# A change to a kernel

A Trainium2 kernel in Tile for eight cores. Each change is traced through the code before it is run; then its result is given, and at the end why.

## The inputs

From the reference program:

~~~python
kernel_name = 'mk_conv_preact_d4_conv_nchw16_r4_77368a'
~~~

The reference program's inputs, by name, type and shape, before any split over the cores:

~~~text
x: bfloat16 [8, 16, 128, 128]
L0_conv_w_experts: bfloat16 [3, 16, 16, 3, 3]
L0_conv_bias: bfloat16 [16]
L0_conv_fc_w: bfloat16 [3, 16]
L0_conv_fc_b: bfloat16 [3]
L1_conv_weight: bfloat16 [16, 1, 3, 3]
L3_conv_w1: bfloat16 [64, 128]
L3_conv_w2: bfloat16 [64, 64]
L3_conv_w3: bfloat16 [64, 64]
L3_conv_w4: bfloat16 [64, 64]
L3_conv_w5: bfloat16 [64, 64]
~~~

## The kernel

This version passes the check below.

~~~python
from contextlib import ExitStack
import numpy as np
import concourse.bass as bass
from concourse import mybir
from concourse.libnrt import PhysicalAddress, get_dma_mask_from_physical, logical_to_physical_core_id
from concourse.mybir import AluOpType as A, ActivationFunctionType as F
BF = mybir.dt.bfloat16
F32 = mybir.dt.float32
WP = 132
def input_shard_spec():
    return {"x": (("core_a", "core_b", "hbm"), None, None, None)}
def _bf16(a):
    return np.ascontiguousarray(a.astype(mybir.dt.np(BF)))
def _consts():
    p = np.arange(128)
    j, c = p // 16, p % 16
    same_c = (c[:, None] == c[None, :]).astype(np.float32)
    gm = ((c[:, None] // 2) == (c[None, :] // 2)).astype(np.float32) / 16.0
    dj = j[:, None] - j[None, :]
    ident = np.eye(128, dtype=np.float32)
    pz = np.arange(96)
    tz, cz, gz = pz // 48, (pz % 48) // 3, pz % 3
    ph = np.zeros((128, 96), np.float32)
    ph[cz, pz] = 1.0
    mk = np.zeros((128, 3, 8), np.float32)
    for dy in range(3):
        for jp in range(8):
            mk[:, dy, jp] = (j == jp + dy - 1)
    dc = (c[:, None] == np.arange(16)[None, :]).astype(np.float32)
    mh = np.zeros((128, 128), np.float32)
    mh[pz, np.where(tz == 1, 7, 0) * 16 + cz] = 1.0
    sel = np.zeros((128, 16), np.float32)
    row = np.arange(64)
    sel[row, (row // 32) * 8 + row % 8] = 1.0
    gs = (p[:, None] // 8 == np.arange(16)[None, :]).astype(np.float32)
    biga = np.concatenate([ident, gm, ph, same_c], 1)
    big = np.concatenate([mh, same_c * (dj >= 0), same_c * (dj <= 0), mk.reshape(128, 24), dc, sel, gs], 1)
    rd = np.zeros((16, 8, 128), np.float32)
    rb = np.zeros((16, 8, 128), np.float32)
    rh = np.zeros((16, 6, 96), np.float32)
    for d in range(8):
        rd[c, d, p] = (j == d)
        rb[c, d, p] = np.abs(j - d) <= 1
    for t in range(2):
        for g in range(3):
            rh[cz, 3 * t + g, pz] = (tz == t) & (gz == g)
    small = np.concatenate([rd.reshape(16, -1), rh.reshape(16, -1), rb.reshape(16, -1)], 1)
    h = np.arange(128)
    cnt1 = np.minimum(h + 8, 127) - np.maximum(h - 8, 0) + 1
    hh = 8 * np.arange(16)[None, :] + j[:, None]
    cnt = cnt1[hh][:, :, None] * cnt1[None, None, :] / 289.0 - 1.0
    return dict(biga=_bf16(biga), big=_bf16(big), small=_bf16(small), cnt=_bf16(cnt.reshape(128, 2048)))
def _flat(t):
    return t.rearrange("p a b -> p (a b)")
def _shift3(ap, off, n):
    f = _flat(ap)
    return bass.AP(f.tensor, f.offset + off, [list(f.ap[0]), [1, 3], [1, n]])
def kernel(tc, ins, outs):
    nc = tc.nc
    POOLQ = (3,)
    order = (
        "P00 V000 P40 V001 V400 P50 V401 M00D1 E001 M40D1 P10 V50D E401 P30 V100 V101 M50D1 M10D1 E501 P41 "
        "V30D E101 P01 M30D1 P20 V41A V01D E301 M41D1 P51 M01G1 V20D E411 P11 V51A M20D1 P42 V11D P31 E201 "
        "M51D1 P21 M11G1 V31D V42A P70 E511 M42D1 V21D E421 P52 M31G1 V700 P60 E012 M21D1 V52D P12 V701 V60D "
        "M52G1 E211 P02 V12D E311 P32 V02A M60D2 P43 V32D M12G1 E521 P22 M02D1 E602 P53 V43D P61 V53D M32G1 "
        "V22A P71 V61D E022 P13 M22G1 V71D E321 P03 E432 V13D M61D2 F20 E221 V03D P33 E612 O20 P23 V33D P62 "
        "E032 V23D F00 V62A P72 O00 E232 M62D1 V72D F10 E621 M72D1 P63 O10 E721 P73 V63D V73A E631 F30 E731 "
        "F40 O30 O40 "
    )
    cdata = _consts()
    K = {k: nc.inline_tensor(v, name="k_" + k) for k, v in cdata.items()}
    out = outs[0]
    xi = ins["x"][0]
    V, S, T, G, Q = nc.vector, nc.scalar, nc.tensor, nc.gpsimd, nc.sync
    with (
        tc.sbuf_pool(name="cst", bufs=1) as cp,
        tc.sbuf_pool(name="act", bufs=1) as ap,
        tc.sbuf_pool(name="sm", bufs=1) as sp,
        tc.sbuf_pool(name="mlp", bufs=3) as mp,
        tc.manual_schedule(),
        ExitStack() as late,
        ExitStack() as front,
    ):
        def cst(name, shape, dt=BF):
            return cp.tile(shape, dt, name="c_" + name)
        def small(name, n=1, dt=F32):
            return sp.tile([128, n], dt, name=name)
        XR = ap.tile([128, 16, 128], BF, name="XR")
        X0 = ap.tile([128, 16, WP], BF, name="X0")
        ZS = ap.tile([32, 16, WP], BF, name="ZS")
        ZX = ap.tile([96, 16, WP], BF, name="ZX")
        E0 = cst("e0", [16, 3, 16, 9])
        CA = cst("ca", [128, cdata["biga"].shape[1]])
        C16 = cst("c16", [16, cdata["small"].shape[1]])
        CB = cst("cb", [128, cdata["big"].shape[1]])
        SW = cst("sw", [16, 13])
        fcb = cst("fcb", [128, 3])
        w1n = cst("w1n", [64, 128])
        WN = [cst(f"wn{l}", [64, 2, 64]) for l in (2, 3, 4)]
        w5n = cst("w5n", [64, 2, 64])
        CNT = cst("cnt", [128, 16, 128])
        Q.dma_start(out=XR[:], in_=xi.rearrange("c (r j) w -> j c r w", j=8))
        w_e = ins["L0_conv_w_experts"]
        Q.dma_start(out=E0[:], in_=w_e[:, :, :, :, :].rearrange("n o c a b -> c n o (a b)"))
        Q.dma_start(out=C16[:], in_=K["small"][:, :])
        Q.dma_start(out=CA[:], in_=K["biga"][:, :])
        warm = small("warm", 2)
        V.memset(warm[:], 0.0)
        S.activation(warm[:, 0:1], warm[:, 1:2], F.Exp)
        xr = xi.rearrange("c (r j) w -> c r j w", j=8)
        Q.dma_start(out=CB[:], in_=K["big"][:, :])
        G.dma_start(out=SW[:, 0:3], in_=ins["L0_conv_fc_w"][:, :].rearrange("n c -> c n"))
        G.dma_start(out=SW[:, 3:4], in_=ins["L0_conv_bias"][:, None])
        G.dma_start(out=SW[:, 4:13], in_=ins["L1_conv_weight"][:, :, :, :].rearrange("c one a b -> c (one a b)"))
        G.dma_start(out=fcb[:], in_=ins["L0_conv_fc_b"][None, :].broadcast_to([128, 3]))
        G.dma_start(out=ZS[0:16, 1:16, 2:130], in_=xr[:, 0:15, 7, :])
        G.dma_start(out=ZS[16:32, 0:15, 2:130], in_=xr[:, 1:16, 0, :])
        G.dma_start(out=ZS[0:16, 0:1, 2:130], in_=xi[:, 1:2, :])
        G.dma_start(out=ZS[16:32, 15:16, 2:130], in_=xi[:, 126:127, :])
        Q.dma_start(out=w1n[:], in_=ins["L3_conv_w1"][:, :])
        for wn, l in zip(WN, (2, 3, 4)):
            Q.dma_start(out=wn[:], in_=ins[f"L3_conv_w{l}"][:, :].unsqueeze(1).broadcast_to([64, 2, 64]))
        Q.dma_start(out=w5n[:], in_=ins["L3_conv_w5"][:, :].unsqueeze(1).broadcast_to([64, 2, 64]))
        Q.dma_start(out=CNT[:], in_=K["cnt"][:, :].rearrange("p (r w) -> p r w", r=16))
        def cut(t, pos, n):
            pos[0] += n
            return t[:, pos[0] - n:pos[0]]
        pa_, pb_ = [0], [0]
        ID, gmb, phb, SC = cut(CA, pa_, 128), cut(CA, pa_, 128), cut(CA, pa_, 96), cut(CA, pa_, 128)
        MHL, VP, VN = cut(CB, pb_, 128), cut(CB, pb_, 128), cut(CB, pb_, 128)
        MK = cut(CB, pb_, 24).rearrange("p (a b) -> p a b", a=3)
        DC, SEL, GS = cut(CB, pb_, 16), cut(CB, pb_, 16), cut(CB, pb_, 16)
        VB = (VP, SC, VN)
        RD = C16[:, 0:1024].rearrange("c (d p) -> c d p", d=8)
        RH = C16[:, 1024:1600].rearrange("c (d p) -> c d p", d=6)
        RB = C16[:, 1600:2624].rearrange("c (d p) -> c d p", d=8)
        HZ = cst("hz", [128, 640])
        V.memset(HZ[:], 0.0)
        mhalf = small("mhalf", 2)
        V.memset(mhalf[:, 0:1], -0.5)
        V.memset(mhalf[:, 1:2], 0.5)
        one = small("one")
        V.memset(one[:], 1.0)
        ones = cst("ones", [128, 128], F32)
        V.memset(ones[:], 1.0)
        onec = cst("onec", [128, 1])
        V.memset(onec[:], 1.0)
        EPS = small("EPS", 2)
        V.memset(EPS[:, 0:1], 0.0)
        V.memset(EPS[:, 1:2], 1e-5)
        Y = ap.tile([128, 16, WP], BF, name="Y")
        ZY = ap.tile([96, 16, WP], BF, name="ZY")
        X1 = ap.tile([128, 16, 128], BF, name="X1")
        X2 = ap.tile([128, 18, 144], BF, name="X2")
        H = ap.tile([128, 18, 128], BF, name="H")
        XN = ap.tile([128, 16, WP], BF, name="XN")
        H3 = ap.tile([128, 18, 128], BF, name="H3")
        WH0 = cst("wh0", [96, 8, 16])
        WF = cst("wf", [128, 2, 5, 128], F32)
        WS = cst("ws", [128, 2, 5, 128])
        W5 = cst("w5", [128, 2, 32])
        V.memset(ZS[:, :, 0:2], 0.0)
        V.memset(ZS[:, :, 130:132], 0.0)
        V.memset(WH0[:], 0.0)
        V.memset(Y[:, :, 0:2], 0.0)
        V.memset(Y[:, :, 130:132], 0.0)
        V.memset(ZY[:], 0.0)
        V.memset(X2[:, :, 0:8], 0.0)
        V.memset(X2[:, :, 136:144], 0.0)
        V.memset(X2[:, 0:18:17, 8:136], 0.0)
        V.memset(H[:, 0:18:17, :], 0.0)
        V.memset(XN[:, :, 0:2], 0.0)
        V.memset(XN[:, :, 130:132], 0.0)
        V.memset(WF[:, :, 4, :], 0.0)
        V.memset(W5[:], 0.0)
        W45 = cst("w45", [128, 2, 2, 64])
        V.memset(W45[:], 0.0)
        if True:
            pr = front.enter_context(tc.psum_pool(name="pr", bufs=6))
            pa = front.enter_context(tc.psum_pool(name="pa", bufs=1))
            SMP = pa.tile([128, 512], F32, name="SMP")
            SM, PW = SMP[:, 0:128], SMP[:, 128:512]
            DUM = pa.tile([128, 512], F32, name="DUM")
            def acc_tile():
                return pr.tile([128, 512], F32, name="acc")
            def heat(n, w=384):
                for _ in range(n):
                    T.matmul(DUM[:, 0:w], HZ[:, 0:128], HZ[:, 128:128 + w], start=True, stop=True)
            def rows(q):
                return slice(4 * q, 4 * q + 4)
            def stat_pre(bn, mm, bias=None, both=None):
                V.bn_aggr(mm[:], bn[:].rearrange("p a b -> p (a b)"))
                if both is not None:
                    V.tensor_tensor(mm[:], mm[:], both, A.add)
                if bias is not None:
                    V.tensor_scalar(mm[:, 0:1], mm[:, 0:1], bias, None, A.add)
                V.scalar_tensor_tensor(mm[:, 1:2], mm[:, 0:1], mm[:, 0:1], mm[:, 1:2], A.mult, A.add)
            def variance(ve, ms):
                V.scalar_tensor_tensor(ve[:], ms[:, 0:1], ms[:, 0:1], ms[:, 1:2], A.mult, A.subtract, reverse1=True)
            def stat_post(ps, tag):
                ms, ve = small("ms" + tag, 2), small("ve" + tag)
                V.tensor_tensor(ms[:], ps, EPS[:], A.add)
                variance(ve, ms)
                return ms, ve
            def power(ve, tag, k=0):
                rs = small("rs" + tag)
                G.tensor_tensor(rs[:], ve[:], mhalf[:, k:k + 1], A.pow)
                return rs
            ME = cst("me", [128, 3, 3, 8, 16])
            MH = cst("mh", [96, 3, 2, 16])
            EV = E0[:].rearrange("c n o d -> c n d o")
            pj = [acc_tile() for b in range(4)]
            def expand(jp):
                dys = [dy for dy in range(3) if 0 <= jp + dy - 1 < 8]
                o_ap = pj[jp // 3][:, (jp % 3) * 144:(jp % 3) * 144 + 144]
                for i, dy in enumerate(dys):
                    T.matmul(o_ap, RD[:, jp + dy - 1, :], EV[:, :, dy * 3:dy * 3 + 3, :],
                             start=(i == 0), stop=(i == len(dys) - 1))
            def me_copy(b):
                n = min(3, 8 - 3 * b)
                S.copy(ME[:, :, :, 3 * b:3 * b + n, :].rearrange("p n d j o -> p (n d) j o"),
                       pj[b][:, :144 * n].rearrange("p (j m o) -> p m j o", j=n, o=16))
            def x0_copy(q):
                S.copy(X0[:, rows(q), 2:130], XR[:, rows(q), :])
            bn0 = sp.tile([128, 3, 6], F32, name="bn0")
            for q in range(3):
                V.bn_stats(bn0[:, q, :], _flat(XR[:, 4 * q:min(4 * q + 4, 11), :]))
            SA = small("SA", 2)
            junk5 = mp.tile([128, 5, 128], BF, name="junk5")
            junk = mp.tile([128, 512], BF, name="junk")
            S.activation(X0[:, 11:16, 2:130], XR[:, 11:16, :], F.Copy, accum_out=SA[:, 0:1])
            S.activation(_flat(junk5[:]), _flat(XR[:, 11:16, :]), F.Square, accum_out=SA[:, 1:2])
            GMF = cst("gmf", [128, 224], F32)
            GM, PH = GMF[:, 0:128], GMF[0:16, 128:224]
            GK, GM75 = cst("gk", [128, 128], F32), cst("gm75", [128, 128], F32)
            S.mul(GK[:], CA[:, 128:256], 1.0 / 2048.0)
            S.mul(GM75[:], CA[:, 128:256], 0.6875)
            S.copy(GMF[:], CA[:, 128:352])
            heat(22)
            for jp in range(4):
                expand(jp)
            T.matmul(SM[:, 0:2], GK[:], SA[:], start=True, stop=False)
            mm0, mt = small("mm0", 2), small("mt")
            stat_pre(bn0, mm0)
            T.matmul(SM[:, 0:2], GM75[:], mm0[:], start=False, stop=True)
            for jp in range(4, 6):
                expand(jp)
            T.matmul(pj[3][:, 96:109], SC[0:16, :], SW[:], start=True, stop=True)
            for jp in range(6, 8):
                expand(jp)
            fcs = small("fcs", 6)
            me_copy(0)
            S.mul(fcs[:, 3:6], fcb[:], 1.0 / 128.0)
            S.mul(fcs[:, 0:3], pj[3][:, 96:99], 0.125)
            wrep = small("wrep", 13)
            S.copy(wrep[:], pj[3][:, 96:109])
            me_copy(1)
            ac = [acc_tile() for q in range(5)]
            PART = [(4 * q, 4) for q in range(3)] + [(12, 2), (14, 2)]
            def part(t, q, off=0, w=128):
                r0, n = PART[q]
                return t[:, r0:r0 + n, off:off + w]
            def acc0(q):
                return ac[q][:, 0:128 * PART[q][1]]
            def id0(q):
                T.matmul(acc0(q), ID, part(XR, q), start=True, stop=False)
            id0(0)
            for t in range(2):
                for g in range(3):
                    T.matmul(pj[3][0:96, 48 * t:48 * t + 48], RH[:, 3 * t + g, :], EV[:, :, 6 * t + g, :],
                             start=(g == 0), stop=(g == 2))
            T.matmul(pj[3][:, 128:192], w1n[:], CA[0:64, 0:64], start=True, stop=True)
            me_copy(2)
            G.tensor_copy(X0[:, :, 1:2], XR[:, :, 1:2])
            G.tensor_copy(X0[:, :, 130:131], XR[:, :, 126:127])
            G.tensor_copy(ZS[:, :, 1:2], ZS[:, :, 3:4])
            G.tensor_copy(ZS[:, :, 130:131], ZS[:, :, 128:129])
            Q.dma_start(out=_flat(ZX[:])[:, 1:2111], in_=_shift3(ZS[:], 0, 2110))
            V.tensor_scalar(mt[:], SA[:, 0:1], 1.0 / 2048.0, None, A.mult)
            V.scalar_tensor_tensor(mt[:], mm0[:, 0:1], 0.6875, mt[:], A.mult, A.add)
            V.tensor_copy(X0[:, rows(0), 2:130], XR[:, rows(0), :])
            ms0, ve0 = stat_post(SM[:, 0:2], "0")
            w1T = cst("w1T", [128, 64])
            S.copy(w1T[:], pj[3][:, 128:192])
            S.copy(MH[:].rearrange("p n t o -> p t n o"), pj[3][0:96, 0:96].rearrange("p (t n o) -> p t n o", t=2, n=3))
            rs0 = power(ve0, "0")
            GR = [(0, 1), (2, 3), (4, 5), (6,), (7,)]
            box = [ap.tile([128, 4, 4 * len(g), 128], BF, name=f"box{i}") for i, g in enumerate(GR)]
            own = nc.partition_id(engines=[mybir.EngineType.Pool, mybir.EngineType.SP])
            cc = late.enter_context(tc.collective(replica_groups=[list(range(8))], shared_outs=[b[:] for b in box], sems=10))
            cc.wait_entry_barrier(synchronizes=[])
            pool_ = small("pool_")
            V.tensor_tensor(pool_[:], mt[:], ms0[:, 0:1], A.subtract)
            fp = small("fp", 3)
            V.tensor_scalar(fp[:], fcs[:, 0:3], pool_[:], None, A.mult)
            ex = small("ex", 4)
            V.tensor_copy(ex[:, 3:4], ms0[:, 0:1])
            mb = small("mb", 2, BF)
            V.tensor_copy(mb[:, 0:1], ms0[:, 0:1])
            b0 = wrep[:, 3:4]
            fr = small("fr", 3)
            V.scalar_tensor_tensor(fr[:], fp[:], rs0[:], fcs[:, 3:6], A.mult, A.add)
            V.tensor_copy(X0[:, rows(1), 2:130], XR[:, rows(1), :])
            lg = SM[:, 16:19]
            T.matmul(lg, ones[:], fr[:], start=True, stop=True)
            id0(1)
            id0(2)
            heat(2)
            id0(3)
            id0(4)
            heat(1)
            nm = small("nm")
            V.tensor_reduce(nm[:], lg, mybir.AxisListType.X, A.max, negate=True)
            smx = small("smx")
            S.activation(ex[:, 0:3], lg, F.Exp, bias=nm[:], accum_out=smx[:])
            S.copy(X0[:, 8:11, 2:130], XR[:, 8:11, :])
            V.reciprocal(smx[:], smx[:])
            V.tensor_scalar(ex[:, 0:3], ex[:, 0:3], smx[:], rs0[:], A.mult, A.mult)
            T.matmul(SM[0:96, 24:28], PH, ex[0:16, :], start=True, stop=True)
            for t in range(2):
                for g in range(3):
                    T.matmul(DUM[0:96, 480:481], RH[:, 3 * t + g, :], SW[:, 4 + 6 * t + g:5 + 6 * t + g],
                             start=(t + g == 0), stop=(t + g == 3))
            T.matmul(DUM[0:16, 384:448], GS, w1T[:], start=True, stop=True)
            w1hf = small("w1hf")
            w1b = sp.tile([16, 64], BF, name="w1b")
            S.copy(w1b[:], DUM[0:16, 384:448])
            S.copy(w1hf[0:96, :], DUM[0:96, 480:481])
            W0 = cst("w0", [128, 3, 128])
            exh = sp.tile([96, 4], F32, name="exh")
            def mix(n, dst, src, e):
                if n == 0:
                    V.tensor_scalar(dst, src, e[:, 0:1], None, A.mult)
                else:
                    V.scalar_tensor_tensor(dst, src, e[:, n:n + 1], dst, A.mult, A.add)
            def mix_dx(n, a, b):
                mix(n, _flat(W0[:, a:b, :]), ME[:, n, a:b].rearrange("p d j o -> p (d j o)"), ex)
            mix_dx(0, 0, 1)
            mix_dx(0, 1, 3)
            mix_dx(1, 0, 1)
            mix_dx(2, 0, 1)
            V.tensor_copy(exh[:], SM[0:96, 24:28])
            mix_dx(1, 1, 3)
            mix(0, WH0[:, 0:8:7, :], MH[:, 0], exh)
            mix_dx(2, 1, 3)
            mix(1, WH0[:, 0:8:7, :], MH[:, 1], exh)
            V.tensor_copy(mb[0:96, 1:2], exh[:, 3:4])
            mix(2, WH0[:, 0:8:7, :], MH[:, 2], exh)
            WHf = _flat(WH0[:])
            bn1 = sp.tile([128, 5, 6], F32, name="bn1")
            BE = small("BE")
            bias0 = BE[:, 0:1]
            def main0(q, dx):
                for i in dx:
                    T.matmul(acc0(q), W0[:, i, :], part(X0, q, 1 + i), start=False, stop=False)
            def halo0(q):
                T.matmul(acc0(q), WHf, part(ZX, q, 2), start=False, stop=True)
            def stat0(q):
                V.bn_stats(bn1[:, q, :], acc0(q))
            for q in range(5):
                main0(q, (0,))
            main0(0, (1, 2))
            halo0(0)
            for i in range(3):
                T.matmul(SM[:, 32:33], W0[:, i, :], mb[:, 0:1], start=(i == 0), stop=False)
            T.matmul(SM[:, 32:33], WHf, mb[0:96, 1:2], start=False, stop=True)
            for q in range(1, 5):
                main0(q, (1, 2))
                halo0(q)
            V.scalar_tensor_tensor(bias0, SM[:, 32:33], -1.0, b0, A.mult, A.add)
            for q in range(5):
                stat0(q)
            ORD = (0, 2, 1, 3, 4, 6, 5, 7)
            pA, pC = acc_tile(), acc_tile()
            for d in range(8):
                T.matmul(pA[:, 64 * d:64 * d + 64], RB[:, ORD[d], :], w1b[:], start=True, stop=True)
            for d in range(8):
                T.matmul(pC[:, 64 * d:64 * d + 64], RD[:, ORD[d], :], w1b[:], start=True, stop=True)
            for i in range(3):
                T.matmul(PW[:, 128 + 64 * i:192 + 64 * i], _flat(WN[i][:]), CA[0:64, 0:64], start=True, stop=True)
            T.matmul(PW[:, 320:336], _flat(w5n[:]), SEL[0:64, :], start=True, stop=True)
            for q in range(5):
                S.activation(part(X1, q).rearrange("p r w -> p (r w)"), acc0(q), F.Identity, bias=bias0)
            E1 = cst("e1", [128, 3, 8], F32)
            e1t = cst("e1t", [128, 3, 8], F32)
            w1s = wrep[:, 4:13].rearrange("p (a b) -> p a b", a=3)
            for dy in range(3):
                tgt = E1 if dy == 0 else e1t
                G.tensor_tensor(tgt[:], MK[:, dy].unsqueeze(1).broadcast_to([128, 3, 8]),
                                w1s[:, dy].unsqueeze(2).broadcast_to([128, 3, 8]), A.mult)
                if dy:
                    G.tensor_tensor(E1[:], E1[:], e1t[:], A.add)
            W1u = cst("w1u", [128, 24, 16])
            G.tensor_tensor(W1u[:], _flat(E1[:]).unsqueeze(2).broadcast_to([128, 24, 16]),
                            DC.unsqueeze(1).broadcast_to([128, 24, 16]), A.mult)
            ac = [acc_tile() for q in range(4)]
            def res1(q):
                T.matmul(ac[q][:], ID, X1[:, rows(q), :], start=True, stop=False)
            res1(0)
            res1(1)
            mm1 = small("mm1", 2)
            stat_pre(bn1, mm1, bias0)
            T.matmul(SM[:, 40:42], GM, mm1[:], start=True, stop=True)
            res1(2)
            res1(3)
            ms1, ve1 = stat_post(SM[:, 40:42], "1")
            rs1 = power(ve1, "1")
            heat(5)
            for q in (0, 1, 3):
                S.activation(Y[:, rows(q), 2:130], X1[:, rows(q), :], F.Abs, scale=-1.0, bias=ms1[:, 0:1])
            ta = mp.tile([128, 4, 128], BF, name="ta")
            V.tensor_scalar(ta[:], X1[:, rows(2), :], ms1[:, 0:1], None, A.subtract)
            W1 = cst("w1", [128, 3, 128])
            V.tensor_scalar(_flat(W1[:]), _flat(W1u[:]), rs1[:], None, A.mult)
            V.scalar_tensor_tensor(Y[:, rows(2), 2:130], ta[:], -1.0, ta[:], A.mult, A.max)
            ZYf = _flat(ZY[:])
            def top(e, r0, n):
                e.dma_start(out=ZYf[0:48, r0 * WP + 1:(r0 + n) * WP - 1], in_=_shift3(Y[112:128], (r0 - 1) * WP, n * WP - 2))
            def bot(e, r0, n):
                e.dma_start(out=ZYf[48:96, r0 * WP + 1:(r0 + n) * WP - 1], in_=_shift3(Y[0:16], (r0 + 1) * WP, n * WP - 2))
            top(Q, 1, 7)
            bot(G, 0, 7)
            top(Q, 8, 8)
            bot(G, 7, 8)
            S.copy(WF[:, :, 0:4:2, :], pA[:].rearrange("p (u k f) -> p u k f", u=2, k=2))
            def main1(q, dx=(0, 1, 2)):
                for i in dx:
                    T.matmul(ac[q][:], W1[:, i, :], Y[:, rows(q), 1 + i:129 + i], start=False, stop=False)
            def halo1(q):
                T.matmul(ac[q][:], W1H[:], ZY[:, rows(q), 2:130], start=False, stop=True)
            main1(0)
            T.matmul(SM[0:96, 48:49], PH, rs1[0:16, :], start=True, stop=True)
            rsh = sp.tile([96, 1], F32, name="rsh")
            V.tensor_copy(rsh[:], SM[0:96, 48:49])
            W1H = cst("w1hl", [96, 128])
            V.tensor_scalar(W1H[:], MHL[0:96, :], w1hf[0:96, :], rsh[:], A.mult, A.mult)
            main1(1)
            main1(2)
            halo1(0)
            main1(3, (0,))
            halo1(1)
            halo1(2)
            main1(3, (1, 2))
            halo1(3)
            S.mul(WF[:, :, 1:4:2, :], pC[:].rearrange("p (u k f) -> p u k f", u=2, k=2), -1.0)
            S.copy(WF[:, 0, 4, 0:64], pC[:, 448:512])
            S.copy(WF[:, 1, 4, 64:128], pC[:, 0:64])
            WT = []
            for i in range(3):
                pt = PW[:, 128 + 64 * i:192 + 64 * i]
                wt = cst(f"wt{i}", [128, 2, 64])
                S.copy(wt[:, 0, :], pt)
                S.mul(wt[:, 1, :], pt, -1.0)
                WT.append(wt)
            p5 = PW[:, 320:336]
            for k in range(2):
                for sg in range(2):
                    S.mul(W5[64 * k:64 * k + 64, sg, 16 * k:16 * k + 16], p5[64 * k:64 * k + 64, :], (0.025, -0.025)[sg])
            SQ = small("SQ", 10)
            V.memset(SQ[:, 8:9], 0.0)
            V.memset(SQ[:, 9:10], 2048.0 * 1e-5)
            s2, s16 = {}, {}
            for q in range(4):
                s2[q] = cst(f"s2{q}", [128, 4, 144])
            def x2(q):
                return X2[:, 1 + 4 * q:5 + 4 * q, :]
            def add2(e, q):
                e.tensor_tensor(s2[q][:, :, 0:142], x2(q)[:, :, 0:142], x2(q)[:, :, 1:143], A.add)
            def evac2(q):
                S.activation(x2(q)[:, :, 8:136], ac[q][:].rearrange("p (a b) -> p a b", a=4), F.Identity,
                             accum_out=SQ[:, 2 * q:2 * q + 1])
            def square(q):
                S.activation(junk[:], ac[q][:], F.Square, accum_out=SQ[:, 2 * q + 1:2 * q + 2])
            CL = small("CL", 4)
            for i in range(3):
                for hf in range(2):
                    T.matmul(PW[64 * hf:64 * hf + 64, 336 + i:337 + i], WT[i][0:64, 1, :], onec[0:64, :], start=True, stop=True)
            for i in range(4):
                T.matmul(PW[32 * i:32 * i + 32, 339:340], W5[:, 1, :], onec[:], start=True, stop=True, tile_position=(0, 32 * i))
            p45 = PW[:, 340:372].rearrange("p (s o) -> p s o", s=2)
            T.matmul(p45, WN[2][:].rearrange("p a b -> p (a b)"), W5[0:64, :, 0:16], start=True, stop=True)
            for q in range(4):
                evac2(q)
            S.copy(CL[:], PW[:, 336:340])
            for q in range(4):
                square(q)
            CLH = small("CLH", 2, BF)
            S.copy(CLH[:, 0:1], CL[:, 2:3])
            S.activation(CLH[:, 1:2], CLH[:, 0:1], F.Identity, scale=-1.0, bias=CL[:, 2:3])
            for k in range(2):
                for b in range(2):
                    o = 32 * k + 16 * b
                    S.copy(W45[64 * k:64 * k + 64, :, b, o:o + 16], p45[64 * k:64 * k + 64])
            ncl3 = small("ncl3")
            S.mul(ncl3[:], CL[:, 2:3], -1.0)
            av = [acc_tile() for q in range(4)]
            WH17 = (0,)
            def x17(q):
                V.tensor_tensor(H[:, 1 + 4 * q:5 + 4 * q, :], H[:, 1 + 4 * q:5 + 4 * q, :], x2(q)[:, :, 16:144], A.add)
            def xpart(q, i, lo, start=False):
                o = av[q][:].rearrange("p (r w) -> p r w", r=4)[:, lo:4, :]
                T.matmul(o, VB[i], X2[:, 4 * q + i + lo:4 * q + i + 4, 16:144], start=start, stop=False)
            def xsum(q):
                for i in (1, 2, 0):
                    xpart(q, i, 1 if q == 1 and i == 0 else 0, start=(i == 1))
            def vsum(q, part=(0, 1, 2)):
                for i in part:
                    T.matmul(av[q][:], VB[i], H[:, 4 * q + i:4 * q + i + 4, :], start=(q in WH17 and i == 0), stop=False)
                if q == 0:
                    xpart(0, 2, 3)
            def wide(q, k, st={}):
                if k == 0:
                    st[q] = mp.tile([128, 4, 144], BF, name="s4"), mp.tile([128, 4, 144], BF, name="s8")
                a4, a8 = st[q]
                if k == 0:
                    V.tensor_tensor(a4[:, :, 0:140], s2[q][:, :, 0:140], s2[q][:, :, 2:142], A.add)
                elif k == 1:
                    V.tensor_tensor(a8[:, :, 0:136], a4[:, :, 0:136], a4[:, :, 4:140], A.add)
                else:
                    V.tensor_tensor(H[:, 1 + 4 * q:5 + 4 * q, :], a8[:, :, 0:128], a8[:, :, 8:136], A.add)
            cl = [CL[:, i:i + 1] for i in range(3)]
            b5 = small("b5")
            add2(G, 2)
            add2(G, 3)
            add2(V, 0)
            wide(0, 0)
            add2(V, 1)
            wide(0, 1)
            wide(1, 0)
            wide(0, 2)
            wide(1, 1)
            x17(0)
            wide(1, 2)
            wide(2, 0)
            wide(2, 1)
            for q in (1, 2, 3):
                xsum(q)
            vsum(0)
            wide(2, 2)
            T.matmul(SM[:, 52:62], GK[:], SQ[:], start=True, stop=True)
            for i in range(4):
                for k in range(2):
                    T.matmul(SM[32 * i:32 * i + 32, 76:77], W5[:, 0, :], CLH[:, k:k + 1], start=(k == 0), stop=(k == 1), tile_position=(0, 32 * i))
            S.activation(b5[:], SM[:, 76:77], F.Identity, bias=CL[:, 3:4])
            ms2, ve2 = small("ms2", 2), small("ve2")
            DM = cst("dm", [128, 128])
            V.tensor_reduce(ms2[:], SM[:, 52:62].rearrange("p (q s) -> p s q", s=2), mybir.AxisListType.X, A.add)
            variance(ve2, ms2)
            sd2 = power(ve2, "2", 1)
            CE, RQ, c0r = small("CE", 2), small("RQ", 2), small("c0r")
            c0, rq = CE[:, 0:1], RQ[:, 0:1]
            sq, sqf = small("sq", 1, BF), small("sqf")
            G.tensor_scalar(sq[:], sd2[:], 289.0, 0.0, A.mult, A.add)
            G.tensor_copy(sqf[:], sq[:])
            V.tensor_scalar(DM[:], ID, ms2[:, 0:1], -289.0, A.mult, A.mult)
            wide(3, 0)
            DS = cst("ds", [128, 128])
            V.tensor_scalar(DS[:], ID, sd2[:], 289.0, A.mult, A.mult)
            wide(3, 1)
            wide(3, 2)
            V.reciprocal(rq, sqf[:])
            G.tensor_scalar(c0, ms2[:, 0:1], -289.0, 0.0, A.mult, A.add)
            G.tensor_tensor(c0r[:], c0, rq, A.mult)
            G.tensor_tensor(RQ[:, 1:2], rq, rq, A.mult)
            G.tensor_scalar(CE[:, 1:2], sqf[:], sqf[:], 1e-5, A.mult, A.mult)
            def edges(t, r0, n):
                return t[:, r0:r0 + n, :].rearrange("p r (g e) -> p r g e", e=8)[:, :, 0:16:15, :]
            def mpass(q):
                o = av[q][:].rearrange("p (r w) -> p r w", r=4)
                lo, n = (1, 3) if q == 0 else (0, 3) if q == 3 else (0, 4)
                T.matmul(edges(o, lo, n), DM[:], edges(CNT, 4 * q + lo, n), start=False, stop=False)
                if q in (0, 3):
                    T.matmul(o[:, q, :], DM[:], CNT[:, 5 * q, :], start=False, stop=False)
            def close(q):
                T.matmul(av[q][:], DS[:], X2[:, 1 + 4 * q:5 + 4 * q, 8:136], start=False, stop=True)
            vsum(1)
            for q in range(4):
                mpass(q)
            vsum(2, (0, 1))
            close(0)
            close(1)
            vsum(2, (2,))
            close(2)
            vsum(3)
            close(3)
            heat(9)
            bn3 = sp.tile([128, 4, 6], F32, name="bn3")
            for q in range(4):
                V.bn_stats(bn3[:, q, :], av[q][:])
                S.activation(XN[:, rows(q), 2:130], av[q][:].rearrange("p (r w) -> p r w", r=4), F.Identity, scale=rq, bias=c0r[:])
            def sums(q, e, k, st={}):
                if k == 0:
                    st[q] = mp.tile([128, 4, 128], BF, name="t3")
                    e.tensor_tensor(st[q][:], XN[:, rows(q), 1:129], XN[:, rows(q), 3:131], A.add)
                else:
                    e.tensor_tensor(H3[:, 1 + 4 * q:5 + 4 * q, :], st[q][:], XN[:, rows(q), 2:130], A.add)
            sums(0, G, 0)
            sums(0, G, 1)
            mm3 = small("mm3", 2)
            stat_pre(bn3, mm3, both=CE[:])
            T.matmul(SM[:, 72:74], GM, mm3[:], start=True, stop=True)
            sums(1, V, 0)
            ms3, ve3 = small("ms3", 2), small("ve3")
            V.tensor_tensor(ms3[:], SM[:, 72:74], RQ[:], A.mult)
            variance(ve3, ms3)
            rs3 = power(ve3, "3b")
            m3 = ms3[:, 0:1]
            M3 = small("M3", 2, BF)
            S.copy(XN[:, 8:16, 1:131:129], m3.unsqueeze(2).broadcast_to([128, 8, 2]))
            S.copy(M3[:, 0:1], m3)
            S.mul(H3[:, 0:18:17, :], m3.unsqueeze(2).broadcast_to([128, 2, 128]), 3.0)
            sums(1, V, 1)
            S.activation(H3[:, 1:9, 0:128:127], H3[:, 1:9, 0:128:127], F.Identity, bias=m3)
            V.tensor_tensor(M3[:, 1:2], m3, M3[:, 0:1], A.subtract)
            sums(2, V, 0)
            V.tensor_scalar(_flat(WS[:, 0, 0:2, :]), _flat(WF[:, 0, 0:2, :]), rs3[:], None, A.mult)
            S.activation(_flat(WS[:, 0, 2:5, :]), _flat(WF[:, 0, 2:5, :]), F.Copy, scale=rs3[:])
            S.activation(_flat(WS[:, 1, :, :]), _flat(WF[:, 1, :, :]), F.Copy, scale=rs3[:])
            sums(2, V, 1)
            sums(3, V, 0)
            sums(3, V, 1)
        OUT = ap.tile([128, 4, 512], BF, name="OUT")
        front.close()
        with tc.psum_pool(name="pm", bufs=4) as pm, tc.sbuf_pool(name="hh", bufs=1) as hp:
            sends, held = [x[1] for x in order.split() if x[0] == "O"], []
            def transfers(arm, g, sem, r0, r1):
                us = GR[g]
                q, nj, j0 = us[0] // 2, 4 * len(us), 4 * (us[0] % 2)
                rank = arm.logical % 8
                root = logical_to_physical_core_id(arm.logical - rank, arm.node_id_4, trn_type="TRN2")
                pa = PhysicalAddress.from_phys(root)
                es = [e for e in range(16) if get_dma_mask_from_physical(arm.pa.phys, root) >> e & 1]
                per = len(es) // nj
                tr = []
                for j in range(nj):
                    p0 = 16 * (j0 + j)
                    d = dict(rid=pa.rid, pnc=pa.pnc, write_sem=cc.sems[sem].sem)
                    tr.append(bass.RemoteDMATransfer(
                        dma_engine_mask=sum(1 << e for e in es[per * j:per * j + per]),
                        pieces=[([OUT[p0:p0 + 16, q, 128 * r:128 * r + 128]],
                                 [bass.Dst(box[g][16 * rank:16 * rank + 16, r, j, :], **d)]) for r in range(r0, r1)]))
                return tr, per * nj
            def send(g, r0=0, r1=4):
                held.extend((g, a, a + 2, 2 * g + a // 2) for a in range(r0, r1, 2))
                if sends.index(str(held[0][0])) >= 3 and len(held) < 4:
                    return
                inc = {h: {} for h in held}
                for arm in tc.SwitchCoreId([mybir.EngineType.Pool], n=256):
                    rank = arm.logical % 8
                    for h in held:
                        tr, k = transfers(arm, h[0], h[3], h[1], h[2])
                        if rank:
                            inc[h][rank] = k
                            cc.remote_dma_fused(tr)
                with tc.If(own == 0):
                    for h, a, b, _ in held:
                        us, n = GR[h], sends.index(str(h))
                        q, nj, j0 = us[0] // 2, 4 * len(us), 4 * (us[0] % 2)
                        for k in range(a, b):
                            h0 = 32 * q + 8 * k + j0
                            (Q if k < (4, 3, 0, 0, 0)[n] else G).dma_start(out=out[0, :, h0:h0 + nj, :].rearrange("c j w -> j c w"),
                                        in_=OUT[16 * j0:16 * j0 + 16 * nj, q, 128 * k:128 * k + 128])
                    for w in held:
                        h, a, b, sem = w
                        us = GR[h]
                        q = us[0] // 2
                        cc.wait_inc(cc.sems[sem], sum(inc[w].values()), acquire=[box[h][:, a:b]])
                        ov = out[1:8, :, 32 * q:32 * q + 32, :]
                        if len(us) == 2:
                            Q.dma_start(out=ov[:, :, 8 * a:8 * b].rearrange("a c h w -> (a c) (h w)"), in_=box[h][16:128, a:b].rearrange("p r j w -> p (r j w)"))
                        else:
                            ov = ov.rearrange("a c (r jj j) w -> (a c) r jj (j w)", jj=2, j=4)[:, a:b, us[0] % 2, :]
                            Q.dma_start(out=ov, in_=box[h][16:128, a:b].rearrange("p r j w -> p r (j w)"))
                held.clear()
            HT = [hp.tile([128, 8, 2, 512], BF, name=f"h{c}") for c in "xme"]
            HE = hp.tile([128, 16, 128], BF, name="he3")
            HM3, HE3 = [[_flat(t[:])[:, 0:2048] for t in ts] for ts in ((XR, X1, X0, Y), (X2, H, CNT, HE))]
            def unit(t, u, b, n=1):
                o = 1024 * (u % 2) + 512 * b
                return t[u // 2][:, o:o + 512 * n]
            neg = {}
            ps_, po_ = {}, {}
            cl0 = small("cl0")
            W4 = small("W4", 8)
            G.memset(W4[:, 0:2], -1.0)
            G.memset(W4[:, 2:4], -3.0)
            BI = pm.tile([128, 2, 512], F32, name="ps")
            def bias_l0():
                for i in range(2):
                    T.matmul(BI[:, 0, 2 * i:2 * i + 2], WS[:, 0, 3 - i, :], M3[:], start=True, stop=True)
                V.scalar_tensor_tensor(W4[:, 4:8], BI[:, 0, 0:4], 1.0, W4[:, 0:4], A.mult, A.mult, accum_out=cl0[:])
            def span(t, u, n=1):
                return t[:, u:u + n].rearrange("p u k f -> p (u k f)")
            last_ = {}
            def after_split(first):
                slots.append(None)
                old = slots[-5] if len(slots) > 4 else None
                for v in old or ():
                    tc.add_manual_dep(first.ins, v.ins.name, mybir.DependencyInfo(mybir.DependencyClass.Sync, mybir.DependencyReason.DATA), reason="slot reuse")
            slots, slot_of = [None], {}
            def step_p(u8, l):
                q, u = u8 // 2, u8 % 2
                ps = ps_[u8] = pm.tile([128, 2, 512], F32, name="ps")
                mms = []
                if l == 0:
                    for k in range(2):
                        mm = [(WS[:, u, 2 * k + 1, :], XN[:, 4 * q:4 * q + 4, 2:130]), (WS[:, u, 2 * k, :], H3[:, 1 + 4 * q:5 + 4 * q, :])]
                        if u == k:
                            mm.append((WS[:, u, 4, :], H3[:, 4 * q + 2 * u:4 * q + 2 * u + 4, :]))
                        if k and len(slots) == 1:
                            bias_l0()
                        for i, (w, r) in enumerate(mm):
                            mms.append(T.matmul(ps[:, k, :], w, r, start=(i == 0), stop=(i == len(mm) - 1)))
                else:
                    w = WT[l - 1]
                    for i, (sg, t) in enumerate(zip((0, 1, 0), HT)):
                        for b in range(2):
                            for a in range(2):
                                sl = slice(64 * a, 64 * a + 64)
                                mms.append(T.matmul(ps[64 * (b ^ a):64 * (b ^ a) + 64, a, :], w[sl, sg, :], t[sl, u8, b ^ a, :],
                                                    start=(i == 0), stop=(i == 2)))
                after_split(mms[0])
                last_[u8] = mms[-1]
                slot_of[u8] = len(slots) - 1
            def step_v(u8, l, how):
                if how in "01":
                    dst, src = HT[0][:, u8, int(how), :], ps_[u8][:, int(how), :]
                else:
                    dst, src = span(HT[0], u8), _flat(ps_[u8][:])
                b = cl[l - 1] if l else cl0[:]
                if l == 3:
                    for k in range(2):
                        if how not in "01" or int(how) == k:
                            neg[u8, k] = how in "A1"
                    dst = unit(HM3, u8, int(how)) if how in "01" else unit(HM3, u8, 0, 2)
                    if how in "A1":
                        v = S.activation(dst, src, F.Relu, scale=-1.0, bias=ncl3[:])
                    else:
                        v = V.tensor_scalar(dst, src, b, 0.0, A.add, A.min)
                elif how in "A1":
                    v = S.activation(dst, src, F.Identity, bias=b)
                else:
                    v = V.tensor_scalar(dst, src, b, None, A.add)
                if how in "01":
                    if how == "0" and l == 0:
                        tc.declare_no_dep(v.ins, last_[u8].ins, reason="other bank")
                    mates = slots[slot_of[u8]] or []
                    for m in mates:
                        tc.declare_no_dep(v.ins, m.ins, reason="other bank")
                    slots[slot_of[u8]] = mates + [v]
            def step_f(g):
                po_[g] = pm.tile([128, 2, 512], F32, name="ps")[:, 0, :]
                mms = []
                for i, (w, sg, t) in enumerate(((W45, 0, HT[0]), (W45, 1, HT[1]), (W45, 0, HT[2]), (W5, 1, HM3), (W5, 0, HE3))):
                    for s_i in range(2):
                        for u in GR[g]:
                            if w is W45:
                                o = 64 * (u % 2)
                                mms.append(T.matmul(po_[g][o:o + 64], W45[:, sg, s_i, :], t[:, u, s_i, :],
                                                    start=(i == 0 and s_i == 0), stop=False, tile_position=(0, o)))
                                continue
                            o = 64 * (u % 2) + 32 * s_i
                            sn = 0 if t is HM3 and neg[u, s_i] else sg
                            mms.append(T.matmul(po_[g][o:o + 32], w[:, sn, :], unit(t, u, s_i),
                                                start=False, stop=(i == 4), tile_position=(0, o)))
                after_split(mms[0])
            def step_o(g):
                q, u = GR[g][0] // 2, GR[g][0] % 2
                p = slice(64 * u, 64 * u + 64 * len(GR[g]))
                for a, b in ((0, 2), (2, 4)) if str(g) == sends[4] else ((0, 4),):
                    c = slice(128 * a, 128 * b)
                    V.scalar_tensor_tensor(OUT[p, q, c].rearrange("p (r w) -> p r w", w=128), po_[g][p, c].rearrange("p (r w) -> p r w", w=128), b5[p, :],
                                           XN[p, 4 * q + a:4 * q + b, 2:130], A.add, A.add)
                    send(g, a, b)
            for step in order.split():
                k, a = step[0], int(step[1])
                if k == "P":
                    step_p(a, int(step[2]))
                elif k == "V":
                    step_v(a, int(step[2]), step[3])
                elif k == "M":
                    n = int(step[4])
                    (G if step[3] == "G" else V).tensor_scalar(span(HT[1], a, n), span(HT[0], a, n), 0.0, None, A.min)
                elif k == "E":
                    n = int(step[3])
                    if step[2] != "3":
                        S.activation(span(HT[2], a, n), span(HT[1], a, n), F.Exp)
                        continue
                    hv = [(u, b) for u in range(a, a + n) for b in range(2)]
                    while hv:
                        m = 1
                        while m < len(hv) and neg[hv[m]] == neg[hv[0]]:
                            m += 1
                        S.activation(unit(HE3, *hv[0], m), unit(HM3, *hv[0], m), F.Exp, scale=-1.0 if neg[hv[0]] else 1.0)
                        hv = hv[m:]
                elif k == "F":
                    step_f(a)
                elif k == "O":
                    step_o(a)
~~~

## The check

Each version is built for the chip and then run in the instruction-level simulator with its race detector on. The run must end, and the outputs must be finite and agree with the reference within bounds. A version can fail by a data race, a semaphore race, a deadlock, NaN or inf, wrong values, a read of memory that it has not written, or a refusal by the build. The simulator fills memory that was never written with NaN and refuses most reads of bytes that still belong to an earlier tile. Tile gives a tile its slot at its first write; tiles of one tag take their slots in the order in which the code first writes them, while other ready work may be reordered; a deadlock over slots is found when the kernel is built. The race detector takes semaphore waits and drains, with what follows from them, as order. Queue order serves between TensorE's matmuls and transposes, except in the row-tile case below; on another engine it does not order a compute instruction's write after an earlier compute instruction's read, whatever the distance. It also counts as data races, when nothing orders them, two engines on one PSUM bank and 32-partition quadrant, reads included; two matmuls from different row tiles of one tiling mode into one bank and quadrant; and two Pool instructions in which different Q7 cores both read or both write the same 16 partitions, the cores being counted from each operand's start partition. A wait on an engine's compute instruction covers its earlier compute instructions. Most reads of SBUF or PSUM bytes last written under another tensor's name are refused, padding included.

## Change 1, to the kernel above

~~~diff
--- before.py
+++ after.py
@@ -59,13 +59,13 @@
     nc = tc.nc
     POOLQ = (3,)
     order = (
-        "P00 V000 P40 V001 V400 P50 V401 M00D1 E001 M40D1 P10 V50D E401 P30 V100 V101 M50D1 M10D1 E501 P41 "
-        "V30D E101 P01 M30D1 P20 V41A V01D E301 M41D1 P51 M01G1 V20D E411 P11 V51A M20D1 P42 V11D P31 E201 "
-        "M51D1 P21 M11G1 V31D V42A P70 E511 M42D1 V21D E421 P52 M31G1 V700 P60 E012 M21D1 V52D P12 V701 V60D "
-        "M52G1 E211 P02 V12D E311 P32 V02A M60D2 P43 V32D M12G1 E521 P22 M02D1 E602 P53 V43D P61 V53D M32G1 "
-        "V22A P71 V61D E022 P13 M22G1 V71D E321 P03 E432 V13D M61D2 F20 E221 V03D P33 E612 O20 P23 V33D P62 "
-        "E032 V23D F00 V62A P72 O00 E232 M62D1 V72D F10 E621 M72D1 P63 O10 E721 P73 V63D V73A E631 F30 E731 "
-        "F40 O30 O40 "
+        "P00 P10 V00A V100 P20 V101 M00D1 E001 M10D1 P01 V20D E101 P40 V01A M20D1 P50 E201 M01D1 V40D E011 "
+        "P21 V500 V501 P11 V21A M40D2 P30 V11D E402 M21G1 P60 M11D1 V30D E111 P41 V600 V601 P02 M30D1 E211 "
+        "M60G1 V41D P12 E301 P51 V02D V12A P31 M41D1 V51A P70 M02D2 V31D E021 M51G1 P03 V70D E121 P22 E411 "
+        "M31D1 P42 V03D E311 M70G1 P13 V42D E511 P32 V22A V13D M42G1 E602 P52 V32D P71 V52D E032 P61 M22D2 "
+        "M52G1 F00 V61D E222 V71D P23 E421 M61G1 O00 P33 M71D1 E521 V23D P43 E711 P53 V33D E231 V43D E331 F10 "
+        "E611 V53D P62 E431 O10 P72 E531 V62D F20 V72A M62D1 E621 M72D1 P63 O20 E721 P73 V63D V73D E631 F30 "
+        "E731 F40 O30 O40 "
     )
     cdata = _consts()
     K = {k: nc.inline_tensor(v, name="k_" + k) for k, v in cdata.items()}
~~~

### Trace

1. The diff has one hunk, the string `order`. It permutes the P, V, M, E, F and O steps and changes some engine letters and widths.
   - Buffers: the `ps` slots (`pm`, bufs=4, two PSUM banks each), `HT[0..2]`, `HM3`, `HE3`, `neg`, `slots`.
   - Through `sends`, also the order of the remote sends and the queue choice of the local output DMAs.
   - Shapes, pools and semaphore counts stay textually the same.

2. Token completeness. P must appear for units 0-7 and layers 0-3.
   - Layer 0: P00 P10 P20 P40 P50 P30 P60 P70. Layer 1: P01 P21 P11 P41 P51 P31 P71 P61. Layer 2: P02 P12 P22 P42 P32 P52 P62 P72. Layer 3: P03 P13 P23 P33 P43 P53 P63 P73. That is 32.
   - Each has its V. Splits are V100/V101, V500/V501 and V600/V601, all at layer 0.
   - M at layer 0: 0, 1, 2, 4-5 (`M40D2`), 3, 6, 7. Layer 1: 0, 2, 1, 4, 5, 3, 6, 7. Layer 2: 0-1 (`M02D2`), 4, 2-3 (`M22D2`), 5, 6, 7.
   - E covers the same units; the two-unit ones are E402, E602, E222 and E032. Nothing is dropped.

3. Does any step read stale layer data? This would be silent, since Tile orders by program order.
   - Unit 0: V00A, M00D1, E001, P01, V01A, M01D1, E011, P02, V02D, M02D2, E021, P03, V03D, E032, F00.
   - Unit 1: M10D1, E101 precede P11; M11D1, E111 precede P12. V12A precedes `M02D2`, which needs both units; E121 precedes P13.
   - Unit 2: E201 before P21, E211 before P22, E222 before P23.
   - Unit 3: E301 before P31, E311 before P32. V32D precedes `M22D2`, then E222, P33.
   - Units 4/5: V40D, V500, V501 precede `M40D2`, then E402, then P41 and P51. E411 precedes P42, E511 P52, E421 P43, E521 P53.
   - Units 6/7: M60G1 and M70G1 both precede E602, which precedes P71 and P61. E711 precedes P72, E611 P62, E621 P63, E721 P73.
   - Every chain is in order.

4. Does a wide or early write destroy values still needed? `M02D2` overwrites `HT[1][0:2]` after P02 and P12 have read layer 1. `M22D2` follows P22 and P32. `M42G1` follows P42, and `M52G1` follows P52. E021 writes `HT[2][0]` after P02. Layer 3 writes `HM3` instead of `HT[0]`, so F still finds layer 2 in all three `HT` tensors. No value is lost.

5. Slots. P00 is first written, then BI inside it (`if k and len(slots) == 1: bias_l0()`), then the others. Bookkeeping counts BI as 0 and P00 as 1. It is enough if each tile n finds tile n-4 evacuated earlier in the string:
   - P01(4) after BI; P40(5) after V00A; P50(6) after V100 and V101; P21(7) after V20D; P11(8) after V01A; P30(9) after V40D.
   - P60(10) after V501; P41(11) after V21A; P02(12) after V11D; P12(13) after V30D; P51(14) after V601; P31(15) after V41D; P70(16) after V02D.
   - P03(17) after V12A; P22(18) after V51A; P42(19) after V31D; P13(20) after V70D; P32(21) after V03D; P52(22) after V22A; P71(23) after V42D; P61(24) after V13D.
   - F00(25) after V32D; P23(26) after V52D; P33(27) after V71D; P43(28) after V61D; P53(29) after O00; F10(30) after V23D; P62(31) after V33D; P72(32) after V43D.
   - F20(33) after V53D; P63(34) after O10; P73(35) after V62D; F30(36) after V72A; F40(37) after O20.
   - No tile waits for a later evacuation, so no slot cycle forms.

6. Split evacuations remove dependencies. V100 runs on VectorE over bank 0 of P10, and V101 on ScalarE over bank 1. `declare_no_dep(v.ins, last_[u8].ins` drops only the last matmul, which is the final k=1 one in bank 1. The k=0 group that V100 and V500 read is two earlier matmuls, for V600 three; those remain dependencies. `declare_no_dep` between mates concerns different banks and different halves of `HT[0][u8]`. The Trainium skill's PSUM page makes collisions a matter of bank and quadrant, so these two may overlap.

7. Does the reuse edge point at the right tile? At index n, `slots[-5]` is entry n-4. P10 is entry 2, and P50(6) takes edges to V100 and V101. P50 is 6 and its reuser P60 is 10; P60 is 10 and its reuser P51 is 14. The BI offset could mislead at index 4, where P01 may take P00's physical slot while the entry is `None`. P00 is now evacuated by the single V00A, so no no-dep pair exists there and ordinary tracking covers it. Indices 5 and 6 agree with either reading, since P10 is third by first write. The one inversion of release order in the middle is V42D before V22A; both are unsplit.

8. Operands of changed engines. V00A is `S.activation(dst, src, F.Identity, bias=b)` with `cl0` written by VectorE in `bias_l0` before it; Tile orders the two engines. M21G1, M60G1, M51G1, M70G1, M42G1, M52G1 and M61G1 read and write SBUF only, so the GPSIMD ban on PSUM is not touched. All start at partition 0, so each Q7 core keeps its own partitions.

9. Layer-3 signs. All eight V?3 are now D. `neg[u8, k] = how in "A1"` becomes False for both k. E731 runs with scale 1.0, and `step_f` uses `sn = sg`, the 1 half of W5, which holds -0.025 for min values. The former A form used relu of the negated value; the pair stays consistent. E032 merges four halves into `unit(HE3, 0, 0, 4)`, elements 0 to 2047 of X2: in range and written before F00 reads.

10. Sends. `sends` becomes 0, 1, 2, 3, 4. O00, O10 and O20 each put two entries in `held` and flush at once. O30 leaves two and returns; O40's first half makes three and returns; its second makes four and flushes. `str(g) == sends[4]` still picks group 4, a single-unit one. Semaphore indices `2 * g + a // 2` run 0 to 9 with sems=10, one per entry. Only group order within n=0..2 changed, and groups 0, 1 and 2 have equal geometry. The queue tuple `(4, 3, 0, 0, 0)[n]` is therefore met by like shapes.

11. Could core 0's waits stall others? Waits sit inside `tc.If(own == 0)`; other cores' sends depend on their own OUT writes and not on those waits. No Pool M step follows O00, so compute does not queue behind those waits. How `wait_inc` is lowered is not printed, but it waits on the same counts.

12. PSUM row tiles: layers 1-3 write bank a from row half a, unchanged. Reuse of a slot by another P or F follows its evacuation (step 5). No cross-row-tile meeting appears.

13. Weighing. The riskiest new access is P50's matmuls into P10's slot after the split V100/V101; `tc.add_manual_dep(first.ins, v.ins.name, ...)` with entry 2 closes it. Data order, slots, signs and sends all hold. The forecast is a pass, the residue being the builder's unseen slot choice.

Verdict before the run: it passes the check (chance of passing: 90 in 100).

### Result

The version passed the check.

## Why change 1 passed

A near version read memory that it had not written, or went out of bounds:

~~~text
concourse.bass_interp.WorkerFailure: Worker process crashed during simulation: 1 (exit code 1), 2 (exit code 1), 3 (exit code 1), 4 (exit code 1), 5 (exit code 1), 6 (exit code 1), 7 (exit code 1), 8 (exit code 1)
Worker 1 raised RuntimeError: Attempt to read data for sbuf tensor he3_704 (id: 131) accessed memory that's uninitialized
(The other workers' errors are in this exception's `raised`, and on stderr.)
~~~

From that version to this one:

~~~diff
--- before.py
+++ after.py
@@ -64,6 +64,6 @@
         "M60G1 V41D P12 E301 P51 V02D V12A P31 M41D1 V51A P70 M02D2 V31D E021 M51G1 P03 V70D E121 P22 E411 "
         "M31D1 P42 V03D E311 M70G1 P13 V42D E511 P32 V22A V13D M42G1 E602 P52 V32D P71 V52D E032 P61 M22D2 "
-        "M52G1 F00 V61D E222 V71D P23 E421 M61G1 O00 P33 M71D1 E521 V23D P43 E711 P53 V33D E231 F10 V43D E331 "
-        "E611 V53D P62 E431 O10 P72 E531 V62D F20 V72A M62D1 E621 M72D1 P63 O20 E721 P73 V63D F30 V73D E631 "
+        "M52G1 F00 V61D E222 V71D P23 E421 M61G1 O00 P33 M71D1 E521 V23D P43 E711 P53 V33D E231 V43D E331 F10 "
+        "E611 V53D P62 E431 O10 P72 E531 V62D F20 V72A M62D1 E621 M72D1 P63 O20 E721 P73 V63D V73D E631 F30 "
         "E731 F40 O30 O40 "
     )
~~~

The place most easily broken is where `step_f` meets the last exponentials. Its pass `(W5, 0, HE3)` reads `unit(t, u, s_i)` for every `u in GR[g]`, and `k == "E"` with layer 3 writes those bytes. Tile takes dependencies from program order, so an F step placed before its E becomes the earlier reader; nothing makes it wait.

The near version shows this. It had `F30 V73D E631`. `GR[3]` is `(6,)`, and unit 6 maps to `t[3]`, the tile `HE` named `he3`, which no earlier step writes. The message reports uninitialized `he3_704`. The only other reader of `HE` is F40, which follows E631 and E731 there too, so F30's read is the one named.

The same version had `F10 V43D E331`. `GR[1]` is `(2, 3)` and unit 3 lies in `H`, written earlier under that name; that read would find old finite box sums, likely wrong values (not run alone).

This version has `E231 V43D E331 F10` and `E631 F30`. The others hold too: E032 precedes F00, E431 and E531 precede F20, E731 precedes F40. The deciding rule comes from the code's program order, and from the check's ban on unwritten reads.

On a chip. No chip run of this version is shown, and a pass in the simulator leaves that open.

The trace in hindsight. The forecast was right. Step 3 came nearest, but closed with "Every chain is in order" after following only unit 0 through to its F step; E before F was never tested for groups 1 to 4, where the near version failed. Step 5's slot recount holds.

Step 7 is false in "The one inversion of release order in the middle is V42D before V22A": P71 is 23 and P61 is 24, yet V61D precedes V71D, so there are two, the second also unsplit. Its "Indices 5 and 6 agree with either reading" holds only for 6: by first write, index 5 would reuse BI's slot while entry 1 is P00's, which is harmless because neither BI nor P00 has a split evacuation. Step 11 is false in "it waits on the same counts": `cc.wait_inc` executes nothing by default; later accesses to the `acquire` boxes wait.

The result settles, for the simulator, that the slot choice left open in steps 7 and 13 did no harm; it does not show which slot each tile took.

To carry over. When a step string such as `order` is permuted, check for every F group that all layer-3 E steps of its units come earlier. A reversed pair reads unwritten bytes in a fresh tile like `he3`, and likely old finite data in a reused one like `H`.
